# A change to a kernel

A Trainium2 kernel in Tile. Each change is traced through the code before it is run; then its result is given, and at the end why.

## The inputs

From the reference program:

~~~python
kernel_name = 'mk_adaln_d1_jaxref_r8_f4a0f6'
~~~

The reference program's inputs, by name, type and shape:

~~~text
L0_attn_x: float32 [2, 1024, 256]
L0_attn_Wq: float32 [256, 2048]
L0_attn_bq: float32 [2048]
L0_attn_Wk: float32 [256, 2048]
L0_attn_bk: float32 [2048]
L0_attn_Wv: float32 [256, 2048]
L0_attn_bv: float32 [2048]
L0_attn_Wo: float32 [2048, 256]
L0_attn_bo: float32 [256]
L0_ffn_wq_gate: int32 [704, 256]
L0_ffn_s_gate: float32 [704]
L0_ffn_wq_up: int32 [704, 256]
L0_ffn_s_up: float32 [704]
L0_ffn_wq_down: int32 [256, 704]
L0_ffn_s_down: float32 [256]
L0_c: float32 [2, 256]
L0_wmod: float32 [256, 1536]
~~~

## The kernel

This version passes the check below.

~~~python
from contextlib import ExitStack
import numpy as np
import concourse.bass as bass
import concourse.tile as tile
from concourse import mybir
from concourse.bass import ts
from concourse.masks import make_identity
from concourse._compat import with_exitstack
F32 = mybir.dt.float32
I32 = mybir.dt.int32
AF = mybir.ActivationFunctionType
ALU = mybir.AluOpType
PSUM = bass.MemoryType.PSUM
P = 128
B, S, D = 2, 1024, 256
H, DH = 16, 128
HID = 704
NT = S // P
KC = D // P
HG = 2
NG = H // HG
NF = (HID + P - 1) // P
QB = 512
NB = S // QB
EPS = 1e-5
ZERO_POINT = 128.0
SCALE = DH ** -0.5
MASKED = -1e37
FLT_MAX = float(np.finfo(np.float32).max)
@with_exitstack
def adaln_block(ctx: ExitStack, tc: tile.TileContext, a, cos_d, sin_d, out):
    nc = tc.nc
    pool = lambda name, bufs, **k: ctx.enter_context(tc.tile_pool(name=name, bufs=bufs, **k))
    const = pool("const", 1)
    small = pool("small", 6)
    xnp = pool("xn", 5)
    fpool = pool("f", 2)
    ps_tr = pool("ps_tr", 2, space=PSUM)
    ps_mm = pool("ps_mm", 2, space=PSUM)
    ps_sc = pool("ps_sc", 2, space=PSUM)
    x = [const.tile([P, NT, D], F32, name=f"x{b}") for b in range(B)]
    x_d = a["L0_attn_x"]
    rows = const.tile([66, P], F32, name="rows")
    nc.gpsimd.memset(rows, 0.0)
    R_BQ, R_BK, R_BV, R_C, R_SD, R_SG, R_SU = 0, 16, 32, 48, 52, 54, 60
    def load_x(b, eng):
        for q in range(4):
            eng.dma_start(
                x[b][:, 2 * q : 2 * q + 2, :],
                x_d[b, 2 * q * P : (2 * q + 2) * P, :].rearrange("(t p) d -> p t d", p=P),
            )
    load_x(0, nc.sync)
    for r, name in ((R_BQ, "L0_attn_bq"), (R_BK, "L0_attn_bk"), (R_BV, "L0_attn_bv")):
        nc.scalar.dma_start(rows[r : r + H, :], a[name].rearrange("(h p) -> h p", p=P))
    nc.scalar.dma_start(rows[R_C : R_C + 4, :], a["L0_c"].rearrange("b (k p) -> (b k) p", p=P))
    nc.scalar.dma_start(rows[R_SD : R_SD + 2, :], a["L0_ffn_s_down"].rearrange("(k p) -> k p", p=P))
    full = (HID // P) * P
    for r, name in ((R_SG, "L0_ffn_s_gate"), (R_SU, "L0_ffn_s_up")):
        nc.scalar.dma_start(rows[r : r + NF - 1, :], a[name][:full].rearrange("(k p) -> k p", p=P))
        nc.scalar.dma_start(
            rows[r + NF - 1 : r + NF, : HID - full],
            a[name][full:].rearrange("(k p) -> k p", k=1),
        )
    ident = const.tile([P, P], F32, name="ident")
    make_identity(nc, ident)
    mask = const.tile([P, NT, P], F32, name="mask")
    nc.gpsimd.memset(mask, 0.0)
    nc.gpsimd.affine_select(
        out=mask[:, NT - 1, :],
        in_=mask[:, NT - 1, :],
        compare_op=ALU.is_ge,
        fill=MASKED,
        base=0,
        pattern=[[-1, P]],
        channel_multiplier=1,
    )
    eps_t = const.tile([P, 1], F32, name="eps_t")
    nc.gpsimd.memset(eps_t, EPS)
    ones = const.tile([P, P], F32, name="ones")
    nc.gpsimd.memset(ones, 1.0)
    cols = const.tile([P, 66], F32, name="cols")
    modT = const.tile([P, 4, KC, B], F32, name="modT")
    gate = {
        (n, b): const.tile([P, D], F32, name=f"g{n}{b}") for n in ("a", "b") for b in range(B)
    }
    bo_bc = const.tile([P, D], F32, name="bo_bc")
    nc.scalar.dma_start(bo_bc, a["L0_attn_bo"].rearrange("(o d) -> o d", o=1).to_broadcast([P, D]))
    bvacc = const.tile([P, D], F32, name="bvacc")
    nc.gpsimd.memset(bvacc, 0.0)
    wmod = fpool.tile([P, KC, 6 * D], F32, tag="f", name="wmod")
    for k in range(KC):
        nc.scalar.dma_start(wmod[:, k, :], a["L0_wmod"][k * P : (k + 1) * P, :])
    pt = ps_tr.tile([P, 512], F32, tag="tr", name="pt_cols")
    nc.tensor.transpose(pt[:, :66], rows, ident[:66, :66])
    nc.vector.tensor_copy(cols, pt[:, :66])
    sc = const.tile([P, B, KC], F32, name="sc")
    nc.scalar.activation(sc.rearrange("p b k -> p (b k)"), cols[:, R_C : R_C + 4], AF.Silu)
    sc_bc = fpool.tile([P, B, KC, P], F32, tag="f", name="sc_bc")
    for b in range(B):
        for k in range(KC):
            nc.vector.tensor_scalar(sc_bc[:, b, k, :], ones, sc[:, b, k : k + 1], None, ALU.mult)
    pm = ps_mm.tile([P, 512], F32, tag="mm", name="pm")
    for n, m in enumerate((0, 1, 3, 4)):
        for f in range(KC):
            at = (n * KC + f) * B
            for k in range(KC):
                nc.tensor.matmul(
                    pm[:, at : at + B],
                    wmod[:, k, m * D + f * P : m * D + (f + 1) * P],
                    sc[:, :, k],
                    start=(k == 0),
                    stop=(k == KC - 1),
                )
    nc.vector.tensor_copy(modT.rearrange("p n f b -> p (n f b)"), pm[:, : 4 * KC * B])
    for n in (1, 3):
        nc.vector.tensor_scalar(modT[:, n], modT[:, n], 1.0, None, ALU.add)
    for n, m in (("a", 2), ("b", 5)):
        for b in range(B):
            pg = ps_mm.tile([P, 512], F32, tag="mm", name=f"pg_{n}{b}")
            for k in range(KC):
                nc.tensor.matmul(
                    pg[:, :D],
                    sc_bc[:, b, k, :],
                    wmod[:, k, m * D : (m + 1) * D],
                    start=(k == 0),
                    stop=(k == KC - 1),
                )
            sgn = xnp.tile([P, D], F32, tag="xn", name=f"sgn_{n}{b}")
            nc.vector.tensor_scalar(sgn, pg[:, :D], 0.0, 2.0, ALU.is_ge, ALU.mult)
            mag = xnp.tile([P, D], F32, tag="xn", name=f"mag_{n}{b}")
            nc.vector.tensor_scalar(mag, pg[:, :D], -1.0, None, ALU.mult)
            nc.vector.scalar_tensor_tensor(mag, pg[:, :D], 0.25, mag, ALU.max, ALU.max)
            nc.vector.scalar_tensor_tensor(gate[n, b], sgn, -1.0, mag, ALU.add, ALU.mult)
    hpool = pool("hT", 1)
    wpool = pool("w", 2)
    vpool = pool("v", 2)
    qkpool = pool("qk", 2)
    rot = pool("rot", 2)
    ppool = pool("p", 4)
    ptpool = pool("pT", 1)
    opool = pool("attnT", 2)
    h2pool = pool("h2", 1)
    spool = pool("s", 2)
    ypool = pool("y", 2)
    cos_t = hpool.tile([P, S], F32, name="cos_t")
    sin_t = hpool.tile([P, S], F32, name="sin_t")
    stats = {}
    def ln_stats(b, name):
        mv = small.tile([P, NT, 2], F32, tag="mv", name=f"mv_{name}{b}", bufs=2)
        for t in range(NT):
            st = small.tile([P, 6], F32, tag="st", name=f"st_{name}{b}_{t}")
            nc.vector.bn_stats(st, x[b][:, t, :])
            nc.vector.bn_aggr(mv[:, t, :], st)
        rstd = small.tile([P, NT], F32, tag="rstd", name=f"rstd_{name}{b}", bufs=2)
        nc.scalar.activation(rstd, mv[:, :, 1], AF.Sqrt, bias=eps_t)
        nc.vector.reciprocal(rstd, rstd)
        stats[b, name] = mv, rstd
    xns = {}
    def ln_scale(b, name, blk):
        mv, rstd = stats[b, name]
        for t in range(4 * blk, 4 * blk + 4):
            xn = xnp.tile([P, D], F32, tag="xn", name=f"xn_{name}{b}_{t}")
            nc.vector.tensor_scalar(
                xn, x[b][:, t, :], mv[:, t, 0:1], rstd[:, t : t + 1], ALU.subtract, ALU.mult
            )
            xns[b, name, t] = xn
    def ln_turn(b, name, blk, which, dest):
        for f in range(KC):
            pt = ps_tr.tile([P, 512], F32, tag="tr", name=f"ptx_{name}{b}_{blk}_{f}")
            for j in range(4):
                nc.tensor.transpose(
                    pt[:, ts(j, P)], xns[b, name, 4 * blk + j][:, ts(f, P)], ident
                )
            nc.vector.tensor_scalar(
                dest[:, f, :],
                pt,
                modT[:, which + 1, f, b : b + 1],
                modT[:, which, f, b : b + 1],
                ALU.mult,
                ALU.add,
            )
    wT = {n: const.tile([P, KC, HID], F32, name=f"w{n}T") for n in ("gate", "up")}
    wdT = [const.tile([P, NF, D], F32, name=f"wdT{b}") for b in range(B)]
    deqs = {}
    def ffn_weight_load(n, r_s):
        raw = fpool.tile([P, NF, D], I32, tag="f", name=f"raw_{n}")
        src = a[f"L0_ffn_wq_{n}"]
        nc.scalar.dma_start(raw[:, : NF - 1, :], src[:full].rearrange("(c p) d -> p c d", p=P))
        nc.scalar.dma_start(raw[: HID - full, NF - 1, :], src[full:])
        deq = fpool.tile([P, NF, D], F32, tag="f", name=f"deq_{n}")
        for c in range(NF):
            m = min(P, HID - c * P)
            nc.gpsimd.tensor_scalar(
                deq[:m, c, :],
                raw[:m, c, :],
                -ZERO_POINT,
                cols[:m, r_s + c : r_s + c + 1],
                ALU.add,
                ALU.mult,
            )
        deqs[n] = deq
    def ffn_weight_turn(n, k):
        for c0, c1 in ((0, 4), (4, NF)):
            pt = ps_tr.tile([P, 512], F32, tag="tr", name=f"ptw_{n}{k}{c0}")
            for c in range(c0, c1):
                m = min(P, HID - c * P)
                nc.tensor.transpose(
                    pt[:, (c - c0) * P : (c - c0) * P + m], deqs[n][:m, c, ts(k, P)], ident[:m, :m]
                )
            w = min(c1 * P, HID) - c0 * P
            nc.scalar.copy(wT[n][:, k, c0 * P : c0 * P + w], pt[:, :w])
    def ffn_down_load():
        raw = fpool.tile([P, KC, HID], I32, tag="f", name="raw_down")
        nc.scalar.dma_start(raw, a["L0_ffn_wq_down"].rearrange("(k p) h -> p k h", p=P))
        deq = fpool.tile([P, KC, NF * P], F32, tag="f", name="deq_down")
        nc.gpsimd.memset(deq[:, :, HID:], 0.0)
        for k in range(KC):
            nc.gpsimd.tensor_scalar(
                deq[:, k, :HID],
                raw[:, k, :],
                -ZERO_POINT,
                cols[:, R_SD + k : R_SD + k + 1],
                ALU.add,
                ALU.mult,
            )
        deqs["down"] = deq
    def ffn_down_turn(c0):
        pt = ps_tr.tile([P, 512], F32, tag="tr", name=f"ptw_down{c0}")
        for c in range(c0, c0 + 2):
            for k in range(KC):
                nc.tensor.transpose(
                    pt[:, (c - c0) * D + k * P : (c - c0) * D + (k + 1) * P],
                    deqs["down"][:, k, ts(c, P)],
                    ident,
                )
        for b in range(B):
            nc.vector.tensor_tensor(
                wdT[b][:, c0 : c0 + 2, :],
                pt.rearrange("p (c d) -> p c d", c=2),
                gate["b", b].unsqueeze(1).to_broadcast([P, 2, D]),
                ALU.mult,
            )
    hT = {}
    def load_proj(b, g):
        w = {}
        for n in ("q", "k", "v"):
            t = wpool.tile([P, KC, HG * DH], F32, tag=f"w{n}", name=f"w{n}_{b}{g}")
            nc.sync.dma_start(
                t, a[f"L0_attn_W{n}"][:, ts(g, HG * DH)].rearrange("(k p) n -> p k n", p=P)
            )
            w[n] = t
        weights[b, g] = w
    def load_out(b, g):
        t = wpool.tile([P, HG, D], F32, tag="wo", name=f"wo_{b}{g}")
        nc.sync.dma_start(
            t, a["L0_attn_Wo"][ts(g, HG * DH), :].rearrange("(h p) d -> p h d", p=P)
        )
        if b == 0:
            for h in range(HG):
                c = R_BV + g * HG + h
                bw = small.tile([P, D], F32, tag="bw", name=f"bw_{g}{h}", bufs=2)
                nc.gpsimd.tensor_scalar(bw, t[:, h, :], cols[:, c : c + 1], None, ALU.mult)
                nc.gpsimd.tensor_tensor(bvacc, bvacc, bw, ALU.add)
        for h in range(HG):
            nc.gpsimd.tensor_tensor(t[:, h, :], t[:, h, :], gate["a", b], ALU.mult)
        weights[b, g]["o"] = t
    gbo = {}
    def bias_row():
        pb = ps_mm.tile([P, 512], F32, tag="mm", name="pbias")
        nc.tensor.matmul(pb[:, :D], ones, bvacc, start=True, stop=True)
        nc.vector.tensor_tensor(bo_bc, pb[:, :D], bo_bc, ALU.add)
        for b in range(B):
            gbo[b] = const.tile([P, D], F32, name=f"gbo{b}")
            nc.gpsimd.tensor_tensor(gbo[b], gate["a", b], bo_bc, ALU.mult)
    def add_bias(b, t):
        nc.gpsimd.tensor_tensor(x[b][:, t, :], x[b][:, t, :], gbo[b], ALU.add)
    vs, qks, outs, dens, rdens, probs, pTs = {}, {}, {}, {}, {}, {}, {}
    weights = {}
    def project_v(b, g, t):
        if t == 0:
            vs[b, g] = vpool.tile([P, NT, HG * DH], F32, tag="v", name=f"v_{b}{g}")
        pv = ps_mm.tile([P, 512], F32, tag="mm", name=f"pv_{b}{g}{t}")
        for j in range(2):
            n, r = divmod(t + j, QB // P)
            for k in range(KC):
                nc.tensor.matmul(
                    pv[:, ts(j, HG * DH)],
                    hT[b, n][:, k, ts(r, P)],
                    weights[b, g]["v"][:, k, :],
                    start=(k == 0),
                    stop=(k == KC - 1),
                )
        nc.scalar.copy(vs[b, g][:, t : t + 2, :].rearrange("p t d -> p (t d)"), pv)
    def project_qk(u, s, n):
        b, g, h = u
        head = g * HG + h
        if n == 0:
            qks[u, s] = qkpool.tile([P, S], F32, tag=f"{s}T", name=f"{s}T_{b}{g}{h}")
        dst = qks[u, s]
        pq = ps_mm.tile([P, 512], F32, tag="mm", name=f"p{s}_{b}{g}{h}{n}")
        for k in range(KC):
            nc.tensor.matmul(
                pq,
                weights[b, g][s][:, k, ts(h, DH)],
                hT[b, n][:, k, :],
                start=(k == 0),
                stop=(k == KC - 1),
            )
        c = (R_BQ if s == "q" else R_BK) + head
        sl, half = ts(n, QB), DH // 2
        r1 = rot.tile([P, QB], F32, tag="r1", name=f"r1_{s}{b}{g}{h}{n}")
        for to, of in ((slice(0, half), slice(half, DH)), (slice(half, DH), slice(0, half))):
            nc.vector.scalar_tensor_tensor(
                r1[to], pq[of], cols[of, c : c + 1], sin_t[of, sl], ALU.add, ALU.mult
            )
        nc.vector.scalar_tensor_tensor(
            dst[:, sl], pq, cols[:, c : c + 1], cos_t[:, sl], ALU.add, ALU.mult
        )
        nc.gpsimd.tensor_tensor(dst[:, sl], dst[:, sl], r1, ALU.add)
    def score(u, i):
        b, g, h = u
        tag = f"{b}{g}{h}{i}"
        qT, kT = qks[u, "q"], qks[u, "k"]
        L = (i + 1) * P
        if i == 0:
            dens[u] = small.tile([P, NT], F32, tag="den", name=f"den_{tag}", bufs=2)
            rdens[u] = small.tile([P, NT], F32, tag="rden", name=f"rden_{tag}", bufs=2)
        ps = ps_sc.tile([P, S], F32, tag="sc", name=f"ps_{tag}")
        for c in range(0, L, 512):
            e = min(L, c + 512)
            nc.tensor.matmul(ps[:, c:e], qT[:, ts(i, P)], kT[:, c:e], start=True, stop=True)
        nmax = small.tile([P, 1], F32, tag="nmax", name=f"nmax_{tag}")
        nc.vector.tensor_tensor_reduce(
            ps[:, :L],
            ps[:, :L],
            mask[:, NT - 1 - i :, :].rearrange("p t k -> p (t k)"),
            -SCALE,
            FLT_MAX,
            ALU.add,
            ALU.min,
            nmax,
        )
        return ps, nmax
    def expo(u, i, ps, nmax):
        b, g, h = u
        tag = f"{b}{g}{h}{i}"
        L = (i + 1) * P
        p = ppool.tile([P, S], F32, tag="p", name=f"p_{tag}")
        nc.scalar.activation(
            p[:, :L], ps[:, :L], AF.Exp, bias=nmax, scale=-1.0, accum_out=dens[u][:, i : i + 1]
        )
        probs[u, i] = p
    def turned(u, i):
        b, g, h = u
        tag = f"{b}{g}{h}{i}"
        blk = i // 4
        if i % 4 == 0:
            pTs[u, blk] = ptpool.tile([P, 4 * (blk + 1), QB], F32, tag=f"pT{blk}", name=f"pT_{tag}")
        p = probs.pop((u, i))
        for c in range(0, i + 1, 4):
            e = min(i + 1, c + 4)
            pt = ps_tr.tile([P, 512], F32, tag="tr", name=f"pt_{tag}_{c}")
            for k in range(c, e):
                nc.tensor.transpose(pt[:, ts(k - c, P)], p[:, ts(k, P)], ident)
            nc.scalar.copy(
                pTs[u, blk][:, c:e, ts(i % 4, P)],
                pt[:, : (e - c) * P].rearrange("p (c q) -> p c q", q=P),
            )
    def values(u, blk):
        b, g, h = u
        if blk == 0:
            outs[u] = opool.tile([P, S], F32, tag="o", name=f"o_{b}{g}{h}")
        po = ps_mm.tile([P, 512], F32, tag="mm", name=f"po_{b}{g}{h}{blk}")
        last = 4 * blk + 3
        for k in range(last + 1):
            off = max(0, k - 4 * blk) * P
            nc.tensor.matmul(
                po[:, off:],
                vs[b, g][:, k, ts(h, DH)],
                pTs[u, blk][:, k, off:],
                start=(k == 0),
                stop=(k == last),
            )
        nc.scalar.copy(outs[u][:, ts(blk, QB)], po)
    def project_out(u, t):
        b, g, h = u
        if t == 0:
            nc.vector.reciprocal(rdens[u], dens[u])
        py = ps_mm.tile([P, 512], F32, tag="mm", name=f"py_{b}{g}{h}{t}")
        nc.tensor.matmul(
            py[:, :D], outs[u][:, ts(t, P)], weights[b, g]["o"][:, h, :], start=True, stop=True
        )
        nc.vector.scalar_tensor_tensor(
            x[b][:, t, :], py[:, :D], rdens[u][:, t : t + 1], x[b][:, t, :], ALU.mult, ALU.add
        )
    h2s, gTs = {}, {}
    def new_h2(b, blk):
        where, tag = (hpool, f"hT{blk}") if b else (h2pool, f"h2{blk}")
        h2s[b, blk] = where.tile([P, KC, QB], F32, tag=tag, name=f"h2_{b}{blk}")
        return h2s[b, blk]
    def hidden(b, blk, c):
        if c == 0:
            gTs[b, blk] = fpool.tile([P, NF, QB], F32, tag="f", name=f"gT_{b}{blk}")
        m = min(P, HID - c * P)
        pg = ps_sc.tile([P, S], F32, tag="sc", name=f"pgu_{b}{blk}{c}")
        for j, n in enumerate(("gate", "up")):
            for k in range(KC):
                nc.tensor.matmul(
                    pg[:m, ts(j, QB)],
                    wT[n][:, k, c * P : c * P + m],
                    h2s[b, blk][:, k, :],
                    start=(k == 0),
                    stop=(k == KC - 1),
                )
        sg = spool.tile([P, QB], F32, tag="sg", name=f"sg_{b}{blk}{c}")
        nc.scalar.activation(sg[:m], pg[:m, :QB], AF.Silu)
        nc.vector.tensor_tensor(gTs[b, blk][:m, c, :], sg[:m], pg[:m, QB:], ALU.mult)
    def down(b, blk, j):
        t = blk * 4 + j
        pd = ps_mm.tile([P, 512], F32, tag="mm", name=f"pd_{b}{t}")
        for c in range(NF):
            m = min(P, HID - c * P)
            nc.tensor.matmul(
                pd[:, :D],
                gTs[b, blk][:m, c, ts(j, P)],
                wdT[b][:m, c, :],
                start=(c == 0),
                stop=(c == NF - 1),
            )
        yo = ypool.tile([P, D], F32, tag="yo", name=f"yo_{b}{t}")
        nc.vector.tensor_tensor(yo, pd[:, :D], x[b][:, t, :], ALU.add)
        nc.sync.dma_start(out[b, ts(t, P), :], yo)
    units = [(b, g, h) for b in range(B) for g in range(NG) for h in range(HG)]
    N = len(units)
    def extras(n, i):
        if n == 3 and i == 2:
            ffn_weight_load("gate", R_SG)
        if n == 4 and i in (1, 5):
            ffn_weight_turn("gate", i // 4)
        if n == 5 and i == 2:
            ffn_weight_load("up", R_SU)
        if n == 6 and i in (1, 5):
            ffn_weight_turn("up", i // 4)
        if n == 7 and i == 2:
            ffn_down_load()
        if n == 8 and i in (1, 3, 5):
            ffn_down_turn(i - 1)
        if n == 13 and i == 6:
            ln_stats(1, "a")
        if n == 14 and i in (4, 6):
            ln_scale(1, "a", i // 2 - 2)
        if n == 14 and i in (5, 7):
            blk = i // 2 - 2
            hT[1, blk] = hpool.tile([P, KC, QB], F32, tag=f"hT{blk}", name=f"hT1_{blk}")
            ln_turn(1, "a", blk, 0, hT[1, blk])
        if n == 14 and i == 2:
            bias_row()
        if n == 15:
            add_bias(0, i)
        if n == 20:
            add_bias(1, i)
        if n == 17 and i == 0:
            ln_stats(0, "b")
        if n == 17 and i in (2, 4):
            ln_scale(0, "b", i // 2 - 1)
        if n == 17 and i in (3, 5):
            blk = i // 2 - 1
            ln_turn(0, "b", blk, 2, new_h2(0, blk))
    with tc.manual_schedule():
        load_proj(0, 0)
        nc.scalar.dma_start(cos_t, cos_d)
        nc.scalar.dma_start(sin_t, sin_d)
        load_out(0, 0)
        load_x(1, nc.sync)
        ln_stats(0, "a")
        for blk in range(NB):
            hT[0, blk] = hpool.tile([P, KC, QB], F32, tag=f"hT{blk}", name=f"hT0_{blk}")
            ln_scale(0, "a", blk)
            ln_turn(0, "a", blk, 0, hT[0, blk])
            for s in ("q", "k"):
                project_qk(units[0], s, blk)
        for t in range(0, NT, 2):
            project_v(0, 0, t)
        for n, u in enumerate(units):
            b, g, h = u
            prev = units[n - 1] if n else None
            nxt = units[n + 1] if n + 1 < N else None
            nb, ng = (b, g + 1) if g + 1 < NG else (b + 1, 0)
            more = nb < B
            if h == 0 and more:
                load_proj(nb, ng)
            for i in range(NT):
                ps, nmax = score(u, i)
                if i >= 2:
                    turned(u, i - 2)
                elif prev:
                    turned(prev, i + 6)
                expo(u, i, ps, nmax)
                extras(n, i)
                if i == 0 and nxt:
                    project_qk(nxt, "q", 0)
                    project_qk(nxt, "k", 0)
                if i == 1 and nxt:
                    project_qk(nxt, "q", 1)
                if i == 2 and prev:
                    values(prev, 1)
                if i == 3 and nxt:
                    project_qk(nxt, "k", 1)
                if i in (3, 4, 5) and prev:
                    for t in ((0, 1), (2, 3, 4), (5, 6, 7))[i - 3]:
                        project_out(prev, t)
                if i == 6:
                    values(u, 0)
                if i == 6 and h == 0 and more:
                    load_out(nb, ng)
                if i in (5, 7) and more:
                    project_v(nb, ng, 4 * h + i - 5)
        u = units[-1]
        turned(u, 6)
        hidden(0, 0, 0)
        turned(u, 7)
        hidden(0, 0, 1)
        values(u, 1)
        hidden(0, 0, 2)
        hidden(0, 0, 3)
        for t in range(NT):
            project_out(u, t)
        hidden(0, 0, 4)
        ln_stats(1, "b")
        ln_scale(1, "b", 0)
        hidden(0, 0, 5)
        for c in range(NF):
            hidden(0, 1, c)
            if c in (1, 2, 3, 4):
                down(0, 0, c - 1)
        ln_turn(1, "b", 0, 2, new_h2(1, 0))
        ln_scale(1, "b", 1)
        for c in range(NF):
            hidden(1, 0, c)
            if c in (1, 2, 3, 4):
                down(0, 1, c - 1)
        ln_turn(1, "b", 1, 2, new_h2(1, 1))
        for c in range(NF):
            hidden(1, 1, c)
            if c in (1, 2, 3, 4):
                down(1, 0, c - 1)
        for j in range(4):
            down(1, 1, j)
_INS = [
    "L0_attn_x", "L0_attn_Wq", "L0_attn_bq", "L0_attn_Wk", "L0_attn_bk", "L0_attn_Wv",
    "L0_attn_bv", "L0_attn_Wo", "L0_attn_bo", "L0_ffn_wq_gate", "L0_ffn_s_gate",
    "L0_ffn_wq_up", "L0_ffn_s_up", "L0_ffn_wq_down", "L0_ffn_s_down", "L0_c", "L0_wmod",
]
def _rotary_tables():
    f = np.float32
    inv = f(1.0) / f(10000.0) ** (np.arange(0, DH, 2, dtype=f) / f(DH))
    pos = np.outer(np.arange(S, dtype=f), inv).T
    cos, sin = np.cos(pos), np.sin(pos)
    return (
        np.ascontiguousarray(np.concatenate([cos, cos]).astype(f)),
        np.ascontiguousarray(np.concatenate([sin, -sin]).astype(f)),
    )
def kernel(**inputs):
    import concourse.bacc as bacc
    from concourse.bass_utils import run_bass_kernel_spmd
    nc = bacc.Bacc(
        "TRN2", target_bir_lowering=False, num_devices=1, dynamic_dma_scratch_size=4096
    )
    arrays, args = {}, {}
    def given(name, v):
        v = np.ascontiguousarray(v)
        arrays[name] = v
        return nc.dram_tensor(name, v.shape, mybir.dt.from_np(v.dtype), kind="ExternalInput").ap()
    for name in _INS:
        args[name] = given(f"in_{name}", inputs[name])
    cos, sin = _rotary_tables()
    cos_d, sin_d = given("rotary_cos", cos), given("rotary_sin", sin)
    out = nc.dram_tensor("out_0", (B, S, D), F32, kind="ExternalOutput").ap()
    with tile.TileContext(nc) as tc:
        adaln_block(tc, args, cos_d, sin_d, out)
    r = run_bass_kernel_spmd(nc, [arrays], core_ids=[0])
    return r.results[0]["out_0"]
~~~

## The check

Each version is built for the chip and then run in the instruction-level simulator with its race detector on. The run must end, and the outputs must be finite and agree with the reference within bounds. A version can fail by a data race, a semaphore race, a deadlock, NaN or inf, wrong values, a read of memory that it has not written, or a refusal by the build. The simulator fills memory that was never written with NaN and refuses most reads of bytes that still belong to an earlier tile. Tile gives a tile its slot at its first write; tiles of one tag take their slots in the order in which the code first writes them, while other ready work may be reordered; a deadlock over slots is found when the kernel is built. The race detector takes semaphore waits and drains, with what follows from them, as order. Queue order serves between TensorE's matmuls and transposes, except in the row-tile case below; on another engine it does not order a compute instruction's write after an earlier compute instruction's read, whatever the distance. It also counts as data races, when nothing orders them, two engines on one PSUM bank and 32-partition quadrant, reads included; two matmuls from different row tiles of one tiling mode into one bank and quadrant; and two Pool instructions in which different Q7 cores both read or both write the same 16 partitions, the cores being counted from each operand's start partition. A wait on an engine's compute instruction covers its earlier compute instructions. Most reads of SBUF or PSUM bytes last written under another tensor's name are refused, padding included.

## Change 1, to the kernel above

~~~diff
--- before.py
+++ after.py
@@ -33,10 +33,9 @@
     pool = lambda name, bufs, **k: ctx.enter_context(tc.tile_pool(name=name, bufs=bufs, **k))
     const = pool("const", 1)
     small = pool("small", 6)
-    xnp = pool("xn", 5)
+    xnp = pool("xn", 4)
     fpool = pool("f", 2)
-    ps_tr = pool("ps_tr", 2, space=PSUM)
-    ps_mm = pool("ps_mm", 2, space=PSUM)
+    ps_mm = pool("ps_mm", 4, space=PSUM)
     ps_sc = pool("ps_sc", 2, space=PSUM)
     x = [const.tile([P, NT, D], F32, name=f"x{b}") for b in range(B)]
     x_d = a["L0_attn_x"]
@@ -90,7 +89,7 @@
     wmod = fpool.tile([P, KC, 6 * D], F32, tag="f", name="wmod")
     for k in range(KC):
         nc.scalar.dma_start(wmod[:, k, :], a["L0_wmod"][k * P : (k + 1) * P, :])
-    pt = ps_tr.tile([P, 512], F32, tag="tr", name="pt_cols")
+    pt = ps_mm.tile([P, 512], F32, tag="mm", name="pt_cols")
     nc.tensor.transpose(pt[:, :66], rows, ident[:66, :66])
     nc.vector.tensor_copy(cols, pt[:, :66])
     sc = const.tile([P, B, KC], F32, name="sc")
@@ -136,12 +135,10 @@
     vpool = pool("v", 2)
     qkpool = pool("qk", 2)
     rot = pool("rot", 2)
-    ppool = pool("p", 4)
+    ppool = pool("p", 3)
     ptpool = pool("pT", 1)
     opool = pool("attnT", 2)
     h2pool = pool("h2", 1)
-    spool = pool("s", 2)
-    ypool = pool("y", 2)
     cos_t = hpool.tile([P, S], F32, name="cos_t")
     sin_t = hpool.tile([P, S], F32, name="sin_t")
     stats = {}
@@ -166,7 +163,7 @@
             xns[b, name, t] = xn
     def ln_turn(b, name, blk, which, dest):
         for f in range(KC):
-            pt = ps_tr.tile([P, 512], F32, tag="tr", name=f"ptx_{name}{b}_{blk}_{f}")
+            pt = ps_mm.tile([P, 512], F32, tag="mm", name=f"ptx_{name}{b}_{blk}_{f}")
             for j in range(4):
                 nc.tensor.transpose(
                     pt[:, ts(j, P)], xns[b, name, 4 * blk + j][:, ts(f, P)], ident
@@ -201,7 +198,7 @@
         deqs[n] = deq
     def ffn_weight_turn(n, k):
         for c0, c1 in ((0, 4), (4, NF)):
-            pt = ps_tr.tile([P, 512], F32, tag="tr", name=f"ptw_{n}{k}{c0}")
+            pt = ps_mm.tile([P, 512], F32, tag="mm", name=f"ptw_{n}{k}{c0}")
             for c in range(c0, c1):
                 m = min(P, HID - c * P)
                 nc.tensor.transpose(
@@ -225,7 +222,7 @@
             )
         deqs["down"] = deq
     def ffn_down_turn(c0):
-        pt = ps_tr.tile([P, 512], F32, tag="tr", name=f"ptw_down{c0}")
+        pt = ps_mm.tile([P, 512], F32, tag="mm", name=f"ptw_down{c0}")
         for c in range(c0, c0 + 2):
             for k in range(KC):
                 nc.tensor.transpose(
@@ -350,42 +347,59 @@
             p[:, :L], ps[:, :L], AF.Exp, bias=nmax, scale=-1.0, accum_out=dens[u][:, i : i + 1]
         )
         probs[u, i] = p
+    t32 = [const.tile([P, 4, 2, NT, 32], F32, name=f"t32_{j}") for j in range(2)]
+    for t in t32:
+        nc.gpsimd.memset(t, 0.0)
     def turned(u, i):
         b, g, h = u
-        tag = f"{b}{g}{h}{i}"
-        blk = i // 4
-        if i % 4 == 0:
-            pTs[u, blk] = ptpool.tile([P, 4 * (blk + 1), QB], F32, tag=f"pT{blk}", name=f"pT_{tag}")
+        blk, m, j = i // 4, i // 2, i % 2
+        KT = 4 * (blk + 1)
+        t = t32[m % 2].rearrange("p c j k b -> p (c j k b)")[:, : 4 * 2 * KT * 32]
+        t = t.rearrange("p (c j k b) -> p c j k b", c=4, j=2, k=KT)
         p = probs.pop((u, i))
-        for c in range(0, i + 1, 4):
-            e = min(i + 1, c + 4)
-            pt = ps_tr.tile([P, 512], F32, tag="tr", name=f"pt_{tag}_{c}")
-            for k in range(c, e):
-                nc.tensor.transpose(pt[:, ts(k - c, P)], p[:, ts(k, P)], ident)
-            nc.scalar.copy(
-                pTs[u, blk][:, c:e, ts(i % 4, P)],
-                pt[:, : (e - c) * P].rearrange("p (c q) -> p c q", q=P),
-            )
-    def values(u, blk):
+        nc.vector.transpose(
+            t[:, :, j, : i + 1, :].rearrange("p c k b -> p k c b"),
+            p[:, : (i + 1) * P].rearrange("p (k c a) -> p k c a", c=4, a=32),
+        )
+        if j == 0:
+            return
+        if i % 4 == 1:
+            pTs[u, blk] = ptpool.tile(
+                [P, 4, 4, KT, 32], F32, tag=f"pT{blk}", name=f"pT_{b}{g}{h}{blk}"
+            )
+        at = m % 2 * 2
+        for c in range(4):
+            nc.sync.dma_start(
+                pTs[u, blk][32 * c : 32 * c + 32, :, at : at + 2].rearrange(
+                    "a r j k b -> a r (j k b)"
+                ),
+                t[:, c].rearrange("(r a) j k b -> a r (j k b)", a=32),
+            )
+    pos = {}
+    def values(u, blk, k0, k1):
         b, g, h = u
-        if blk == 0:
+        if blk == 0 and k0 == 0:
             outs[u] = opool.tile([P, S], F32, tag="o", name=f"o_{b}{g}{h}")
-        po = ps_mm.tile([P, 512], F32, tag="mm", name=f"po_{b}{g}{h}{blk}")
+        if k0 == 0:
+            pos[u, blk] = ps_mm.tile([P, 512], F32, tag="mm", name=f"po_{b}{g}{h}{blk}")
+        po = pos[u, blk]
         last = 4 * blk + 3
-        for k in range(last + 1):
-            off = max(0, k - 4 * blk) * P
+        pT = pTs[u, blk].rearrange("p r i k b -> p i r k b")
+        for k in range(k0, k1):
+            off = max(0, k - 4 * blk)
             nc.tensor.matmul(
-                po[:, off:],
+                po[:, off * P :],
                 vs[b, g][:, k, ts(h, DH)],
-                pTs[u, blk][:, k, off:],
+                pT[:, off:, :, k, :],
                 start=(k == 0),
                 stop=(k == last),
             )
-        nc.scalar.copy(outs[u][:, ts(blk, QB)], po)
+        if k1 == last + 1:
+            nc.scalar.copy(outs[u][:, ts(blk, QB)], po)
     def project_out(u, t):
         b, g, h = u
-        if t == 0:
-            nc.vector.reciprocal(rdens[u], dens[u])
+        if t % 4 == 0:
+            nc.vector.reciprocal(rdens[u][:, t : t + 4], dens[u][:, t : t + 4])
         py = ps_mm.tile([P, 512], F32, tag="mm", name=f"py_{b}{g}{h}{t}")
         nc.tensor.matmul(
             py[:, :D], outs[u][:, ts(t, P)], weights[b, g]["o"][:, h, :], start=True, stop=True
@@ -412,7 +426,7 @@
                     start=(k == 0),
                     stop=(k == KC - 1),
                 )
-        sg = spool.tile([P, QB], F32, tag="sg", name=f"sg_{b}{blk}{c}")
+        sg = ppool.tile([P, QB], F32, tag="p", name=f"sg_{b}{blk}{c}")
         nc.scalar.activation(sg[:m], pg[:m, :QB], AF.Silu)
         nc.vector.tensor_tensor(gTs[b, blk][:m, c, :], sg[:m], pg[:m, QB:], ALU.mult)
     def down(b, blk, j):
@@ -427,7 +441,7 @@
                 start=(c == 0),
                 stop=(c == NF - 1),
             )
-        yo = ypool.tile([P, D], F32, tag="yo", name=f"yo_{b}{t}")
+        yo = rot.tile([P, D], F32, tag="r1", name=f"yo_{b}{t}")
         nc.vector.tensor_tensor(yo, pd[:, :D], x[b][:, t, :], ALU.add)
         nc.sync.dma_start(out[b, ts(t, P), :], yo)
     units = [(b, g, h) for b in range(B) for g in range(NG) for h in range(HG)]
@@ -447,8 +461,8 @@
             ffn_down_turn(i - 1)
         if n == 13 and i == 6:
             ln_stats(1, "a")
-        if n == 14 and i in (4, 6):
-            ln_scale(1, "a", i // 2 - 2)
+        if n == 14 and i in (3, 6):
+            ln_scale(1, "a", i // 3 - 1)
         if n == 14 and i in (5, 7):
             blk = i // 2 - 2
             hT[1, blk] = hpool.tile([P, KC, QB], F32, tag=f"hT{blk}", name=f"hT1_{blk}")
@@ -491,39 +505,37 @@
                 load_proj(nb, ng)
             for i in range(NT):
                 ps, nmax = score(u, i)
-                if i >= 2:
-                    turned(u, i - 2)
+                if i >= 1:
+                    turned(u, i - 1)
                 elif prev:
-                    turned(prev, i + 6)
+                    turned(prev, NT - 1)
                 expo(u, i, ps, nmax)
                 extras(n, i)
-                if i == 0 and nxt:
-                    project_qk(nxt, "q", 0)
-                    project_qk(nxt, "k", 0)
-                if i == 1 and nxt:
-                    project_qk(nxt, "q", 1)
-                if i == 2 and prev:
-                    values(prev, 1)
-                if i == 3 and nxt:
-                    project_qk(nxt, "k", 1)
+                if i in (1, 3, 4, 6) and nxt:
+                    project_qk(nxt, *{1: ("q", 0), 3: ("k", 0), 4: ("q", 1), 6: ("k", 1)}[i])
                 if i in (3, 4, 5) and prev:
-                    for t in ((0, 1), (2, 3, 4), (5, 6, 7))[i - 3]:
+                    values(prev, 1, *((0, 2), (2, 4), (4, 8))[i - 3])
+                if i == 7:
+                    values(u, 0, 0, 4)
+                if more and not (b != nb and h == 0):
+                    at = {0: 0, 2: 2, 5: 4, 7: 6}.get(i, NT)
+                    if at < (4 if b == nb else NT):
+                        project_v(nb, ng, at + (4 * h if b == nb else 0))
+                if i == 4 and h == 0 and more:
+                    load_out(nb, ng)
+                if prev:
+                    for t in ((0,), (1,), (2,), (3,), (), (4,), (5,), (6, 7))[i]:
                         project_out(prev, t)
-                if i == 6:
-                    values(u, 0)
-                if i == 6 and h == 0 and more:
-                    load_out(nb, ng)
-                if i in (5, 7) and more:
-                    project_v(nb, ng, 4 * h + i - 5)
         u = units[-1]
-        turned(u, 6)
         hidden(0, 0, 0)
         turned(u, 7)
+        for t in range(4):
+            project_out(u, t)
         hidden(0, 0, 1)
-        values(u, 1)
+        values(u, 1, 0, 8)
         hidden(0, 0, 2)
         hidden(0, 0, 3)
-        for t in range(NT):
+        for t in range(4, NT):
             project_out(u, t)
         hidden(0, 0, 4)
         ln_stats(1, "b")
~~~

### Trace

1. Hunks in order:
   - `xnp` goes from 5 to 4 slots. `ps_tr` goes, and `ps_mm` becomes 4 slots of tag "mm".
   - `pt_cols`, `ptx_`, `ptw_` and `ptw_down` move to tag "mm".
   - `ppool` goes from 4 to 3. `spool` and `ypool` go; `sg` takes tag "p" and `yo` takes tag "r1".
   - `turned` now uses `nc.vector.transpose` into two const tiles `t32`, then four `nc.sync.dma_start` into a reshaped `pTs`.
   - `values` is split by `k0, k1`, with `po` kept in `pos`.
   - `project_out` takes the reciprocal in halves.
   - `ln_scale(1, "a", ...)` moves to i = 3 and 6.
   - The main loop moves `turned`, `project_qk`, `values`, `project_v`, `load_out` and `project_out`; the tail follows.

2. PSUM space: "mm" tiles are 2 KiB, so 4 slots are 4 banks. `ps_sc` tiles are [P, 1024] F32, two banks each, 2 slots, 4 banks. The total is 8 of 8, so it fits.

3. SBUF growth: `t32` adds 2 × 4·2·8·32·4 = 16384 bytes. Removed are one `xn` (1024), one `p` (4096), two `sg` (4096) and two `yo` (2048), 11264 bytes. The net is +5120 bytes; pT keeps its size (4·4·KT·32 equals 4(blk+1)·512). The full total cannot be formed against a printed limit.

4. Transpose indices. A DVE transpose works on 32×32 blocks, so t[32r+a, c, j, k, b] = p[32r+b, 128k+32c+a]. The DMA places it at pT[32c+a, r, at+j, k, b], and at+j = (m%2)*2 + i%2 = i%4. The moving operand `pT[:, off:, :, k, :]` is ordered i, r, b, which is query 128i+32r+b. That matches `po[:, off * P :]`.

5. Are unwritten k blocks read? For i=4, KT=8 and only k 0..4 are written; the rest is memset zero or stale data under the same name. A matmul with key tile k reads only i_in ≥ k−4·blk, hence k ≤ i. The stale blocks are copied but never multiplied. Closed.

6. The DMA source `t[:, c].rearrange("(r a) j k b -> a r (j k b)", a=32)` has dim 0 stepping one partition and r stepping 32 partitions. The Trainium skill's DMA page says an SBUF-side pattern whose later dim steps whole partitions builds but mis-addresses on the chip. Whether the simulator models that is not on the printed lines. It stays an open risk that would appear only at the run.

7. xn with 4 slots: at n=14, four are written at i=3, read by `ln_turn` at i=5, four more written at i=6, read at i=7. At n=17 it goes 2, 3, 4, 5. Four live at most. Closed. The p tag has one live tile plus one being written. Closed.

8. `po` stays open from i=3 to i=5. Between come py (i=3), pq (i=4) and up to two transposes at i=5 (n=4, 14 or 17). Slots come from a free pool, and py and pq are released by their own readers, so three other slots suffice. Closed.

9. pT tags with one slot each: pT0 is first written after `turned(u, 1)` at i=2, and the previous pT0 was read at the previous unit's i=7. pT1 is first written at i=6, and the previous pT1's last read is `values(prev, 1, 4, 8)` at i=5. Closed.

10. Does `load_out` at i=4 wait for ever? "wo" has 2 slots: at n=2, wo(0,0) is read by `project_out(prev, 6)` and 7 at i=7. The sync DMA waits until then. Those readers need outs, weights and rdens, whose producers stand earlier, and score(u,5..7), which need ACT and DVE but not the sync queue behind it. `turned(u, 3)` queued its DMAs before `load_out`. A delay, not a cycle.

11. Does `project_v` have a slot? `vpool = pool("v", 2)` is unchanged. The new lines are `at = {0: 0, 2: 2, 5: 4, 7: 6}.get(i, NT)` and `if at < (4 if b == nb else NT)`. At n=0 (g=0, h=0), i=0 writes v(0,1) into the second slot beside v(0,0). At n=1, t=4 and 6 fill it. At n=2 (g=1, h=0), nb,ng = 0,2, and i=0 gives t=0, creating v(0,2).

12. Who still uses v(0,0) there? prev is (0,0,1), and `values(prev, 1, *((0, 2), (2, 4), (4, 8))[i - 3])` reads `vs[b, g]` of g=0 at i=3, 4 and 5 of n=2. v(0,1) is live for n=2 and 3. So three tiles want two slots, and the first write of v(0,2), `nc.scalar.copy(vs[b, g]...)`, must wait for matmuls written three trips later. Formerly the write stood at i=5, after `values(prev, 1)` at i=2.

13. Can those matmuls go ahead? In the written order of `tc.manual_schedule()`, ACT has expo(u,0), then this copy, then expo(u,1); ScalarE is strict FIFO. PE reaches `values` at i=3 only after score(u,3). The "sc" tag has 2 slots: score(u,2) takes the slot of i=0, freed by expo(u,0), which precedes the copy. score(u,3) needs the slot of i=1, freed by expo(u,1), which is behind the blocked copy.

14. The cycle is: copy to v(0,2) → release of v(0,0) → values(prev,1) matmuls → score(u,3) → expo(u,1) → that same copy. It does not depend on timing. Reordering expo ahead of the copy would break it, but the manual schedule points to written order.

15. n=15 for contrast: the change of b projects v(1,0) only at h=1, where v(0,6) was last read at n=14, i=5. That place is free of the cycle.

16. Remaining places: the half reciprocals read dens 0..3 at t=0 and 4..7 at t=4, both after their expo. `project_out(prev, 4)` at i=5 follows `values(prev, 1, 4, 8)`. In the tail, `turned(u, 7)` precedes `values(u, 1, 0, 8)`. These hold.

17. Weighing: the v slot cycle at n=2 follows from the written order and would be found when the kernel is built, ahead of the DMA addressing risk of step 6, which needs a run. The forecast is a deadlock over the two "v" slots.

Verdict before the run: it deadlocks (chance of passing: 17 in 100).

### Result

The version deadlocked.

~~~text
DeadlockException: Deadlock detected!
Tile v_02_706 (needed by I-712, InstTensorCopy from kernel.py::290) is waiting for a slot of tag 'v' of pool 'v' (bufs=2); all of that tag's slots are held by v_00_348, v_01_387.
Tile ps_0103_757 (needed by I-758, InstMatmult from kernel.py::328) is waiting for a slot of tag 'sc' of pool 'ps_sc' (bufs=2); all of that tag's slots are held by ps_0101_717, ps_0102_736.
If the tiles on a line above must be live at the same time, raise bufs= for their tag or give some of them another tag.
  line 591, in kernel: with tile.TileContext(nc) as tc:
~~~

## Trying a fix

Steps 11 to 14 found it: v_02 waits at i = 0 for v_00, while ps_0103 waits behind ps_0101 and ps_0102. For h = 0, project_v must follow values(prev, 1). Its pv at i = 7 makes n = 20 need load_out after the add_bias calls.

~~~diff
--- before.py
+++ after.py
@@ -519,8 +519,8 @@
                     values(u, 0, 0, 4)
                 if more and not (b != nb and h == 0):
-                    at = {0: 0, 2: 2, 5: 4, 7: 6}.get(i, NT)
+                    at = ({5: 0, 7: 2} if b == nb and h == 0 else {0: 0, 2: 2, 5: 4, 7: 6}).get(i, NT)
                     if at < (4 if b == nb else NT):
                         project_v(nb, ng, at + (4 * h if b == nb else 0))
-                if i == 4 and h == 0 and more:
+                if i == 7 and h == 0 and more:
                     load_out(nb, ng)
                 if prev:
~~~

The new v tile starts after the last reader of the old one, with no third 8192-byte slot. At n = 20, load_out at i = 4 would hold Pool before add_bias(1, 5); py5, po, pv and py6 would then fill "mm" before py7. At i = 7 that wait ends. Both v halves stay covered. The hidden risk is the DMA source stepping 32 partitions in its r dimension, which may give wrong values; it lowers the chance. Chance of passing: 77 in 100.

The patched version was refused by the build.

~~~text
ValueError: I-409: the build refuses the DMA traced at kernel.py:372. Dim 1 of its source access pattern on t32_0_216, [[2048, 32], [65536, 4], [1, 256]] ([step, count] in elements), steps 32 partitions, but only dim 0's step may select partitions of SB. Step partitions in dim 0 only: reorder the other side of the copy instead, or issue one DMA for each step of dim 1.
  line 593, in kernel: r = run_bass_kernel_spmd(nc, [arrays], core_ids=[0])
~~~

### A second try, on top of the first

The first fault is gone: the traceback stands at run_bass_kernel_spmd, after TileContext closed, and the refusal is the one that the v deadlock hid, flagged in step 6. I-409 copies from t32_0_216. Its source pattern has 32 partitions in dim 0, a row of 2048 elements each, then step 65536 with count 4: 65536 / 2048 = 32 partitions. That is the r of `"(r a) j k b -> a r (j k b)"`. The 1,256 run is j, k, b with KT = 4: 2 * 4 * 32. The destination takes its partitions from dim 0 alone, with r in the free dimension, so reordering it cannot remove the source's second partition step. A repair can issue one copy per r, from partitions 32r to 32r + 31. No other printed DMA steps SBUF partitions in a later dim.

~~~diff
--- before.py
+++ after.py
@@ -370,10 +370,11 @@
         at = m % 2 * 2
         for c in range(4):
-            nc.sync.dma_start(
-                pTs[u, blk][32 * c : 32 * c + 32, :, at : at + 2].rearrange(
-                    "a r j k b -> a r (j k b)"
-                ),
-                t[:, c].rearrange("(r a) j k b -> a r (j k b)", a=32),
-            )
+            for r in range(4):
+                nc.sync.dma_start(
+                    pTs[u, blk][32 * c : 32 * c + 32, r, at : at + 2].rearrange(
+                        "a j k b -> a (j k b)"
+                    ),
+                    t[32 * r : 32 * r + 32, c].rearrange("a j k b -> a (j k b)"),
+                )
     pos = {}
     def values(u, blk, k0, k1):
~~~

Each copy now has 32 partitions in dim 0 and one run of 256 or 512 elements on both sides, and the sixteen copies per call cover the same elements as the four did. The queue stays nc.sync and the order stays the written one, so no slot wait changes. What is left open is the stride handling of the 32 by 32 transpose over its 4-D views, and the values, since no version of this change has run yet. Chance of passing: 80 in 100.

The patched version passed the check.

The run confirms that the v deadlock and the DMA refusal are gone under the check; the patched version was not run on a chip. The patch cures both faults. It gives up the early `project_v` calls for h = 0 within one b, now at i = 5 and 7, and issues sixteen copies instead of four. No run tried the `project_v` move without the `load_out` move to i = 7, so the need argued for it at n = 20 rests on the written order and not on a run.

## Why change 1 failed

A tile of tag 'v' gets a slot at its first write, so with bufs=2 that write must be orderable after the last read of the tile two groups back. The deadlock message and the written order give this rule. Before the change the first write stood at i = 5 of h = 0, after `values(prev, 1)` at i = 2.

The second rule is printed in the build's refusal: only dim 0 of an SBUF access pattern may step partitions. The Trainium skill's DMA page says of such a pattern that the chip mis-addresses it.

On a chip. The build stops while the instructions are being ordered, so no program exists and nothing reaches a chip.

The trace in hindsight. Steps 11 to 14 decided the first fault: the third live v tile, then the path through the "sc" slots.

Step 8 is false at "two transposes at i=5 (n=4, 14 or 17)". The turns at n=6 and n=8 also run at i=5, so the list should be n=4, 6, 8, 14 and 17.

Step 6 named the second fault rightly, but its "would appear only at the run" is false, as is step 17's "which needs a run": the build refused the pattern. The patched version issues one DMA per r and does not have it.

Step 10 settles `load_out` for n=2 only. It does not examine n=20, where `add_bias(1, i)` shares the Pool queue with it.

To carry over. When first writes of a slot-limited tile are moved earlier in a hand-ordered schedule, count the tiles whose last read is still to come. Then check whether the blocked instruction's engine queue holds work that those reads need.
